# Transformer layer: causal grouped-query attention, normalisations and SiLU-gated feed-forward

A Trainium2 kernel in raw Bass, and a series of changes to it. Each change is traced through the code, then its result is given.

The kernel runs one transformer layer over four batches of 512 tokens, with every engine's program written by hand and ordered by semaphores. In the first phase PE projects Q, K and V tiles, of which those of Q and K are rotated and split into three bf16 parts. `pass1` then makes query-by-key scores for the row maxima, and `pass2` makes key-by-query scores that ScalarE exponentiates into `Pt` for `pv`. The output projection is added into `y`, which is normalised, transposed into `XH` and `XL`, and passed in a second phase through gated feed-forward tiles. The buffers of the second phase reuse the SBUF bytes of the tensors allocated in `first`, so each first write must come after the last reads of the tensors it overlays. Semaphores primed by VectorE count free slots, and steps of eight groups per batch are software-pipelined by lags that `Section` computes.

## The inputs

The reference program's inputs, by name, type and shape:

~~~text
L0_attn_hidden_states: float32 [4, 512, 512]
L0_attn_Wq: float32 [512, 512]
L0_attn_Wk: float32 [128, 512]
L0_attn_Wv: float32 [128, 512]
L0_attn_Wo: float32 [512, 512]
L0_ffn_w1: float32 [1792, 512]
L0_ffn_mean_w1: float32 [1792, 512]
L0_ffn_w2: float32 [512, 1792]
L0_ffn_mean_w2: float32 [512, 1792]
L0_ffn_w3: float32 [1792, 512]
L0_ffn_mean_w3: float32 [1792, 512]
~~~

## The kernel

This version passes the check below. Parts that the changes do not touch are left out, as marked.

~~~python
from contextlib import ExitStack
import numpy as np
import concourse.bass as bass
from concourse import mybir
F32 = mybir.dt.float32
F32R = mybir.dt.float32r
BF16 = mybir.dt.bfloat16
ALU = mybir.AluOpType
ACT = mybir.ActivationFunctionType
AX_X = mybir.AxisListType.X
P = 128
B, S, D = 4, 512, 512
NH, NKV, HD = 32, 8, 16
GH = NH // NKV
F = 1792
KT = D // P
QT = S // P
NT = F // P
SCALE = float(HD) ** -0.5
EPS = 1e-5
MASKED = -3.0e38
ROWS = 6 * HD
Q_PARTS = (0, 0, 1, 1, 0, 2)
K_PARTS = (0, 1, 0, 1, 2, 0)
U1 = [(0, 0, 4), (1, 0, 2), (1, 2, 2)] + [(t, h, 1) for t in (2, 3) for h in range(GH)]
U2 = [(t, h, 1) for t in (0, 1) for h in range(GH)] + [(2, 0, 2), (2, 2, 2), (3, 0, 4)]
NU = len(U1)
LAST2 = [max(n for n, u in enumerate(U2) if u[0] == t) for t in range(QT)]
LAG = 2
NCO = NT
V_TILE, K_TILE = 5, 4
PROJECT = {0: (V_TILE, "cur"), 1: (2, "cur"), 2: (3, "cur"), 4: (0, "nxt"), 5: (K_TILE, "nxt"), 6: (1, "nxt")}
PROJECT_AT = (3, 5, 7, 8)
TURN = {1: 0, 3: 1}
ROPES = {1: 3, 2: 4, 4: 5, 5: 6, 6: 7}
SPLIT_X = {(2, 10): (0, 1), (3, 9): (2,), (3, 10): (3,)}
FIRST = ((K_TILE, 0), (0, 1), (1, 2))
N_ROPE = 5
OUT_STEP = 4
# ... lines 40 to 54 left out
    def __init__(self, b, prev, cur, nxt):
        self.b, self.prev, self.cur, self.nxt = b, prev, cur, nxt
        self.uses = uses(prev, cur, nxt)
        first, full = len(uses(False, True, True)), len(uses(True, True, True))
        if prev and cur and nxt:
            self.g0, self.parity = b * full + (len(FIRST) + first - full), (len(FIRST) + first) % 2
        else:
            self.g0 = len(FIRST) + (first + 2 * full if prev else 0) + (0 if cur else len(uses(True, True, False)))
            self.parity = self.g0 % 2
        assert full % 2 == 0
    def has(self, who):
        return {"prev": self.prev, "cur": self.cur, "nxt": self.nxt}[who]
    def use(self, what, st):
        n = self.uses.get((what, st))
        return None if n is None else (self.g0 + n, (self.parity + n) % 2)
    def behind(self, st, lag):
        g = st - lag
        if g >= 0:
            return (self.b * NKV + g, g) if self.cur else None
        return (self.b * NKV + g, g + NKV) if self.prev else None
    def tile(self, st, lag):
        g = self.behind(st, lag)
        if g is None or g[1] % 2 == 0:
            return None
        d = st - lag
        j = (d - 1) // 2
        return (self.b * KT + j, j % KT, self.b + j // KT)
def split_tile(sec, st):
    k = {0: 0, 1: 1, 3: 2, 4: 3}.get(st)
    return None if k is None or not sec.prev else ((sec.b - 1) * KT + k, k)
class Run:
    def __init__(self, eng, section):
        self.eng, self.section = eng, section
BANKS_P1, BANK_P2, BANK_O, BANK_G = (0, 1, 5), 2, 4, 6
def hold(eng, semaphore, value, passed):
    eng.wait_ge(semaphore, value)
    if not isinstance(value, int):
        eng.sem_inc(passed, 1)
def layer(nc, xt, x, wqkv, wo, wall, cos, sin, ident, identf, mask, out):
    with ExitStack() as top:
        def sem(name):
            return top.enter_context(nc.semaphore(name))
# ... lines 97 to 154 left out
        fchain = sem("fchain")
        var2_out = sem("var2_out")
        std2_out = sem("std2_out")
        shift2_out = sem("shift2_out")
        normed = sem("normed")
        normed_late = sem("normed_late")
        stored = sem("stored")
        passed = sem("passed")
        PS = top.enter_context(nc.psum_tensor("PS", [P, 8, 512], F32))
        y = top.enter_context(nc.sbuf_tensor("y", [P, B * QT, D], F32))
        idf = top.enter_context(nc.sbuf_tensor("idf", [P, P], F32))
        asum = top.enter_context(nc.sbuf_tensor("asum", [P, 3, NCO], F32))
        few = top.enter_context(nc.sbuf_tensor("few", [P, 6, QT], F32))
        csum, coef, sd, mean, shift, rs = (few[:, n] for n in range(6))
        onesf = top.enter_context(nc.sbuf_tensor("onesf", [P, P], F32))
        bnst = top.enter_context(nc.sbuf_tensor("bnst", [P, QT, 6], F32))
        mv = top.enter_context(nc.sbuf_tensor("mv", [P, QT, 2], F32))
        BANK_Y = 4
        PAIRS = NT // 2
        UNITS = 2 * B
        def turn_bank(n):
            return n % 2 + (2 if n >= (B - 1) * KT else 0)
        o_dram = nc.dram_tensor("o_dram", (KT, 2 * GH, 2 * HD, S), F32, kind="Internal").ap()
        inv_dram = nc.dram_tensor("inv_dram", (KT, 2 * GH, S), F32, kind="Internal").ap()
        k_dram = nc.dram_tensor("k_dram", (3, HD, NKV, S), BF16, kind="Internal").ap()
        with ExitStack() as ctx:
            def sb(name, shape, dt):
                return ctx.enter_context(nc.sbuf_tensor(name, shape, dt))
            NC = NH * HD + 2 * NKV * HD
            NM = 3 * GH * QT
            woH, woL = sb("woH", [P, KT, D], F32R), sb("woL", [P, KT, D], F32R)
            idb, mkw = sb("idb", [P, P], BF16), sb("mkw", [P, S], BF16)
            mk = mkw[:, S - P:S]
            Oe = sb("Oe", [P, S], F32)
            Oc = sb("Oc", [P, KT, S], F32)
            den, inv = sb("den", [P, 2 * GH * S // P], F32), sb("inv", [P, 2 * GH * S // P], F32)
            Inv = sb("Inv", [P, S], F32)
            OH, OL = sb("OH", [P, KT, S], F32R), sb("OL", [P, KT, S], F32R)
            negM = sb("negM", [P, 2, GH, QT], F32)
            mp_all = sb("mp", [P, P], BF16)
            mp = mp_all[:, 0:NM].rearrange("p (a h t) -> p a h t", a=3, h=GH)
            mT = sb("mT", [NM, P], BF16)
            with ExitStack() as first:
                def sb1(name, shape, dt):
                    return first.enter_context(nc.sbuf_tensor(name, shape, dt))
                wqH, wqL = sb1("wqH", [P, KT, NC], F32R), sb1("wqL", [P, KT, NC], F32R)
                xH, xL = sb1("xH", [P, KT, S], F32R), sb1("xL", [P, KT, S], F32R)
                xraw = sb1("xraw", [P, 2, S], F32)
                cs, sn = sb1("cs", [P, S], F32), sb1("sn", [P, S], F32)
                vT = sb1("vT", [P, S], F32)
                masked = sb1("masked", [P, 3, S], BF16)
                rp = sb1("rp", [P, 2, S], F32)
                co = sb1("co", [P, 2, 2, 512], F32)
                parts = sb1("parts", [P, 3, S], BF16)
                Qs, Ks = sb1("Qs", [P, NH, S], BF16), sb1("Ks", [P, NKV, S], BF16)
                Pt = sb1("Pt", [P, 2, GH, S], F32)
                V = sb1("V", [P, QT, NKV, 2 * HD], F32)
            XH, XL = sb("XH", [P, KT, B, S], F32R), sb("XL", [P, KT, B, S], F32R)
            Wr, WH, WL = [], [], []
            for i in range(2):
                Wr.append(sb(f"Wr{i}", [P, 3, 2, 512], F32))
                WH.append(sb(f"WH{i}", [P, 3, 512], F32R))
                WL.append(sb(f"WL{i}", [P, 3, 512], F32R))
            sg = sb("sg", [P, 2, S], F32)
            hH, hL = sb("hH", [P, 2, S], F32R), sb("hL", [P, 2, S], F32R)
            hb, hf = sb("hb", [P, S], F32), sb("hf", [P, S], F32)
            raw = Qs[:].rearrange("p h s -> p (h s)").bitcast(F32)
            Q0 = NH * S // 2 - KT * (NC + D)
            raw_q = raw[:, Q0:Q0 + KT * NC].rearrange("p (k n) -> p k n", k=KT)
            raw_o = raw[:, Q0 + KT * NC:].rearrange("p (k n) -> p k n", k=KT)
            def g_bank(parity):
                return PS[:, BANK_G + parity, :]
            def sections(run):
                run.section(Section(0, False, True, True))
                for b in range(1, B - 1):
                    run.section(Section(b, True, True, True))
                run.section(Section(B - 1, True, True, False))
                run.section(Section(B, True, False, False))
            with nc.Block() as block:
                @block.sync
                def _(sp):
                    for k in range(KT):
                        if k < 2:
                            sp.dma_start(xraw[:, k], xt[0, :, k, :]).then_inc(xt_in[k], 16)
                        sp.dma_start(raw_q[:, k], wqkv[:, k]).then_inc(wq_in[k], 16)
                    for k in range(2, KT):
                        sp.wait_ge(xsplit, k - 1)
                        sp.dma_start(xraw[:, k % 2, :], xt[0, :, k, :]).then_inc(xt_in[k % 2], 16)
                    for dst, src in ((cs[:], cos), (sn[:], sin), (idb[:], ident), (mk, mask), (idf[:], identf),
                                     (raw_o, wo)):
                        sp.dma_start(dst, src).then_inc(raw_in, 16)
                    def load(i, par):
                        for t in range(3):
                            sp.dma_start(Wr[par][:, t], wall[t, i]).then_inc(w_in[par], 16)
                    def load_xt(b, k):
                        hold(sp, xsplit, b * KT + k - 1, passed)
                        sp.dma_start(xraw[:, k % 2, :], xt[b, :, k, :]).then_inc(xt_in[k % 2], 16)
                    def load_co(b, c):
                        hold(sp, co_abs, b * NCO + c + 1, passed)
                        sp.dma_start(co[:, c % 2], wall[b, c]).then_inc(co_in[c % 2], 16)
                    def stack_q(i, r, part, done):
                        hold(sp, done, r + 1, passed)
                        for n in range(6):
                            if Q_PARTS[n] == part:
                                sp.dma_start(Qs[HD * n:HD * (n + 1), 8 * i:8 * i + 8, :],
                                             parts[:, part, :]).then_inc(q_in[i], 16)
                    def keep_k(r, part, done):
                        hold(sp, done, r + 1, passed)
                        sp.dma_start(k_dram[part], parts[:, part, :]).then_inc(k_kept, 16)
                    def stack_k(b, half):
                        hold(sp, k_kept, b * 48, passed)
                        h = slice(4 * half, 4 * half + 4)
                        for n in range(6):
                            sp.dma_start(Ks[HD * n:HD * (n + 1), h, :], k_dram[K_PARTS[n], :, h, :]).then_inc(k_in[half], 16)
                    def stacks(tile, b, r, part):
                        done = (hi_out, mid_out, lo_out)[part]
                        if tile == K_TILE and isinstance(r, int) and r == 0:
                            sp.wait_ge(done, 1)
                            for n in range(6):
                                if K_PARTS[n] == part:
                                    sp.dma_start(Ks[HD * n:HD * (n + 1), :, :], parts[:, part, :]).then_inc(k_in[0], 16)
                        elif tile == K_TILE:
                            keep_k(r, part, done)
# ... lines 278 to 281 left out
                    def section(sec):
                        b = sec.b
                        for st in range(NKV):
                            if not sec.cur and st == 0:
                                sp.wait_ge(p2_done, (B * NKV - 2) * NU)
                                load(0, 0)
                            if sec.nxt and st < NCO // 2:
# ... lines 289 to 312 left out
                            if m:
                                hold(sp, g_free, m[0] + 3, passed)
                                h = GH * sec.behind(st, 1)[1]
                                sp.dma_start(Qs[ROWS:ROWS + 3, h:h + GH, :], mT[:]).then_inc(max_in, 16)
                            t = sec.tile(st, 4)
                            if t:
# ... lines 319 to 327 left out
                            t = sec.tile(st, 3)
# ... lines 329 to 339 left out
                            t = sec.tile(st, 4)
# ... lines 341 to 364 left out
                def _(pool):
                    def weight_diff(it, par):
                        pool.wait_ge(w_in[par], (it + 1) * 48)
                        for t in range(3):
                            w = Wr[par][:, t]
                            pool.tensor_tensor(w[:, 0], w[:, 0], w[:, 1], ALU.subtract).then_inc(w_diff, 1)
                    def split_max(g):
                        m = negM[:, g[1] % 2]
                        hold(pool, max_in, g[0] * 16 + 16, passed)
                        hold(pool, p1_free, g[0] * NU + NU + 3, passed)
                        pool.tensor_copy(mp[:, 0], m).then_inc(max_part, 1)
                        pool.wait_ge(max_part, g[0] * 3 + 1)
                        pool.tensor_tensor(m, m, mp[:, 0], ALU.subtract).then_inc(max_part, 1)
                        hold(pool, max_part, g[0] * 3 + 2, passed)
                        pool.tensor_copy(mp[:, 1], m).then_inc(max_part, 1)
                        pool.wait_ge(max_part, g[0] * 3 + 3)
                        pool.tensor_tensor(mp[:, 2], m, mp[:, 1], ALU.subtract).then_inc(max_split, 1)
                    def rope_add(r, n):
                        pool.wait_ge(g_free, n + 3)
                        pool.tensor_tensor(rp[:, 0], rp[:, 0], rp[:, 1], ALU.add).then_inc(added, 1)
                    def remainder(r):
                        pool.wait_ge(hi_out, r + 1)
                        pool.tensor_tensor(rp[:, 1], rp[:, 0], parts[:, 0], ALU.subtract).then_inc(rest, 1)
                    def low(r):
                        pool.wait_ge(mid_out, r + 1)
                        pool.tensor_tensor(parts[:, 2], rp[:, 1], parts[:, 1], ALU.subtract).then_inc(lo_out, 1)
                    def split_x(b, k):
                        pool.wait_ge(xhigh, b * KT + k + 1)
                        pool.tensor_tensor(xL[:, k], xraw[:, k % 2], xH[:, k].bitcast(F32), ALU.subtract
                                           ).then_inc(xsplit, 1)
                    def diff(b, c):
                        pool.wait_ge(co_in[c % 2], (b * (NCO // 2) + c // 2 + 1) * 16)
                        pool.tensor_tensor(co[:, c % 2, 0], co[:, c % 2, 0], co[:, c % 2, 1],
                                           ALU.subtract).then_inc(co_diff, 1)
                    def section(sec):
                        b = sec.b
                        for st in range(NKV):
# ... lines 402 to 412 left out
                            t = sec.tile(st, 5)
# ... lines 414 to 432 left out
                        if sec.prev:
                            pool.wait_ge(std_out, b)
                            pool.tensor_tensor(shift[:], mean[:], rs[:], ALU.mult).then_inc(shift_out, 1)
                    for k in range(KT):
                        split_x(0, k)
# ... lines 438 to 441 left out
                    for b in range(B):
                        pool.wait_ge(std2_out, b + 1)
                        pool.tensor_tensor(shift[:], mean[:], rs[:], ALU.mult).then_inc(shift2_out, 1)
                @block.scalar
                def _(act):
                    def sign(n3, par, t):
                        act.wait_ge(w_diff, n3 + t + 1)
                        act.activation(Wr[par][:, t, 0], Wr[par][:, t, 0], ACT.Sign).then_inc(w_sign, 1)
                    def sigmoid(n, par):
                        act.wait_ge(gu_done, n * 2 + 1)
                        act.wait_ge(h_out, n + 1)
                        act.activation(sg[:, par], PS[:, 2 * par, :], ACT.Sigmoid).then_inc(sig_out, 1)
                    def std(b):
                        act.wait_ge(var2_out, b + 1)
                        act.activation(rs[:], sd[:], ACT.Sqrt).then_inc(std2_out, 1)
                        act.wait_ge(shift2_out, b + 1)
                        for t in range(QT if b < B - 1 else 2):
                            yt = y[:, b * QT + t, :]
                            act.activation(yt, yt, ACT.Identity, bias=shift[:, t:t + 1], scale=rs[:, t:t + 1]
                                           ).then_inc(normed, 1)
                    def pair(it, first, last):
                        for u in range(UNITS):
                            i, b = u // B, u % B
# ... lines 465 to 474 left out
                    def turned_high(n):
                        act.wait_ge(t_done, n + 1)
                        act.activation(XH[:, n % KT, n // KT, :], PS[:, turn_bank(n), :], ACT.Copy).then_inc(t_high, 1)
                    def begin_ffn():
                        sigmoid(0, 0)
                        sigmoid(1, 1)
                    def high(r):
                        act.wait_ge(added, r + 1)
                        act.activation(parts[:, 0], rp[:, 0], ACT.Copy).then_inc(hi_out, 1)
                    def middle(r):
                        act.wait_ge(rest, r + 1)
                        act.activation(parts[:, 1], rp[:, 1], ACT.Copy).then_inc(mid_out, 1)
                    def exp_unit(g, n):
                        t, h, m = U2[n]
                        w = S - P * t
                        act.wait_ge(p2_done, g[0] * NU + n + 1)
                        if h == 0:
                            act.wait_ge(pv_done, g[0] * QT + t + 1)
                        act.activation(Pt[:, t % 2, h:h + m, P * t:S],
                                       PS[:, BANK_P2 + (g[1] * NU + n) % 2, 0:m * w].rearrange("p (m w) -> p m w", m=m),
                                       ACT.Exp, scale=SCALE).then_inc(exped, 1)
                    def o_copy(g):
                        act.wait_ge(pv_done, g[0] * QT + QT + 2)
                        act.wait_ge(o_kept, g[0] * 16 + 16)
                        act.activation(Oe[:], PS[:, BANK_O, :], ACT.Copy).then_inc(o_out, 1)
                    def abs_sum(b, c):
                        act.wait_ge(co_diff, b * NCO + c + 1)
                        act.activation(co[:, c % 2, 1], co[:, c % 2, 0], ACT.Abs,
                                       accum_out=asum[:, b, c:c + 1]).then_inc(co_abs, 1)
                    def section(sec):
                        b = sec.b
                        for st in range(NKV):
# ... lines 507 to 510 left out
                            for n in range(NU):
# ... lines 512 to 527 left out
                                if n == 7 and st == 7 and sec.prev:
                                    act.wait_ge(var_out, b)
                                    act.activation(rs[:], sd[:], ACT.Sqrt).then_inc(std_out, 1)
                                if not sec.cur and st < 2 and n in (2, 4, 6, 8):
                                    turned_high(4 * st + n // 2 - 1)
# ... lines 533 to 566 left out
                def _(dve):
                    flinks = [0, 0]
                    def flink(ins):
                        ins.then_inc(fchain, 1)
                        flinks[1] += 1
                        return flinks[0] + flinks[1]
                    def weights(n3, par, t):
                        dve.wait_ge(w_sign, n3 + t + 1)
                        w = Wr[par][:, t]
                        a = flink(dve.scalar_tensor_tensor(out=w[:, 0], in0=w[:, 0], scalar=coef[:, t:t + 1],
                                                          in1=w[:, 1], op0=ALU.mult, op1=ALU.add))
                        dve.wait_ge(fchain, a)
                        a = flink(dve.tensor_copy(WH[par][:, t], w[:, 0]))
                        dve.wait_ge(fchain, a)
                        dve.tensor_tensor(WL[par][:, t], w[:, 0], WH[par][:, t].bitcast(F32),
                                          ALU.subtract).then_inc(w_out, 1)
                    def silu(n, par):
                        dve.wait_ge(sig_out, n + 1)
                        a = flink(dve.tensor_tensor(hb[:], PS[:, 2 * par, :], sg[:, par], ALU.mult))
                        dve.wait_ge(fchain, a)
                        dve.wait_ge(gu_done, n * 2 + 2)
                        a = flink(dve.tensor_tensor(hf[:], PS[:, 2 * par + 1, :], hb[:], ALU.mult))
                        dve.wait_ge(fchain, a)
                        a = flink(dve.tensor_copy(hH[:, par], hf[:]))
                        dve.wait_ge(fchain, a)
                        dve.tensor_tensor(hL[:, par], hf[:], hH[:, par].bitcast(F32), ALU.subtract).then_inc(h_out, 1)
                    def accumulate(n, b):
                        for t in range(QT):
                            yt = y[:, b * QT + t, :]
                            dve.wait_ge(y_done, n * QT + t + 1)
                            dve.wait_ge(y_free, n * QT + t + 1)
                            dve.tensor_tensor(yt, PS[:, BANK_Y + t, :], yt, ALU.add).then_inc(y_free, 1)
                    def norm(n, b):
                        for t in range(QT):
# ... lines 601 to 610 left out
                        dve.wait_ge(fchain, a)
                        dve.reciprocal(sd[:], sd[:]).then_inc(var2_out, 1)
                        if b == B - 1:
                            dve.wait_ge(std2_out, b + 1)
                            for t in (2, 3):
                                yt = y[:, b * QT + t, :]
                                dve.tensor_scalar(yt, yt, mv[:, t, 0:1], rs[:, t:t + 1], ALU.subtract,
                                                  ALU.mult).then_inc(normed_late, 1)
                    def pair(it, first, last):
                        if not first:
                            flinks[:] = [(it - 1) * FCH_PAIR + FCH_START, 0]
# ... lines 622 to 637 left out
                    FCH_PAIR = 3 * UNITS + 2 * 6
                    FCH_START = 1 + 2 * 3 + 3 + FCH_PAIR
                    def turned_low(n):
                        dve.wait_ge(t_high, n + 1)
                        dve.tensor_tensor(XL[:, n % KT, n // KT, :], PS[:, turn_bank(n), :],
                                          XH[:, n % KT, n // KT, :].bitcast(F32), ALU.subtract).then_inc(t_out, 1)
                    def coefficients():
                        dve.wait_ge(co_abs, 3 * NCO + 2)
                        flink(dve.tensor_reduce(csum[:, 0:3], asum[:], AX_X, ALU.add))
                    def means():
                        dve.wait_ge(coef_ps, 1)
                        dve.tensor_scalar(coef[:, 0:3], PS[:, 0, 0:3], 1.0 / (F * D), None, ALU.mult).then_inc(coef_out, 1)
                        dve.wait_ge(coef_out, 1)
                    def begin_ffn():
                        weights(0, 0, 2)
                        silu(0, 0)
                        silu(1, 1)
                    links = [0, 0]
                    def link(ins):
                        ins.then_inc(chain, 1)
                        links[1] += 1
                        return links[0] + links[1]
                    def high_x(b, k):
                        dve.wait_ge(xt_in[k % 2], (b * 2 + k // 2 + 1) * 16)
                        dve.tensor_copy(xH[:, k, :], xraw[:, k % 2, :]).then_inc(xhigh, 1)
                    def rope_products(r, use, i):
                        ps, half = g_bank(use[1]), P // 2
                        if i == 0:
                            dve.wait_ge(g_done, use[0] + 1)
                            if not isinstance(r, int) or r:
                                dve.wait_ge(lo_out, r)
                            dve.tensor_tensor(rp[:, 0], ps, cs[:], ALU.mult)
                        elif i == 1:
                            dve.tensor_tensor(rp[0:half, 1], ps[half:P, :], sn[0:half, :], ALU.mult)
                        else:
                            dve.tensor_tensor(rp[half:P, 1], ps[0:half, :], sn[half:P, :], ALU.mult).then_inc(g_free, 1)
                    def maxima(g, n):
                        t, h, m = U1[n]
                        w = P * (t + 1)
                        dve.wait_ge(p1_done, g[0] * NU + n + 1)
                        for i in range(m):
                            bank = PS[:, BANKS_P1[(g[1] * NU + n) % 3], i * w:(i + 1) * w]
                            least = dve.tensor_tensor_reduce(masked[:, (g[1] * NU + n) % 3, i * w:(i + 1) * w], bank,
                                                             mkw[:, S - w:S], -1.0, -MASKED,
                                                             ALU.add, ALU.min, negM[:, g[1] % 2, h + i, t:t + 1])
                        least.then_inc(p1_free, 1)
                    def max_copy(g, use):
                        dve.wait_ge(g_done, use[0] + 1)
                        dve.wait_ge(max_in, g[0] * 16 + 16)
                        dve.tensor_copy(mT[:], g_bank(use[1]).bitcast(BF16)[0:NM, 0:P]).then_inc(g_free, 1)
                    def turn_copy(half, use):
                        dve.wait_ge(g_done, use[0] + 1)
                        dve.tensor_copy(V[:, :, 4 * half:4 * half + 4, 0:HD],
                                        g_bank(use[1])[:, 0:2 * P].rearrange("p (t h d) -> p t h d", t=QT, d=HD)
                                        ).then_inc(g_free, 1)
                    def add_out(b, t, use):
                        yt = y[:, b * QT + t, :]
                        if t == 0:
                            dve.wait_ge(xn_in, B * 16)
                        dve.wait_ge(g_done, use[0] + 1)
                        dve.tensor_tensor(yt, g_bank(use[1]), yt, ALU.add).then_inc(g_free, 1)
                    def statistics(b, t, use):
                        yt = y[:, b * QT + t, :]
                        hold(dve, g_free, use[0] + 3, passed)
                        a = link(dve.bn_stats(bnst[:, t], yt))
                        hold(dve, chain, a, passed)
                        a = link(dve.bn_aggr(mv[:, t], bnst[:, t]))
                        if t == QT - 1:
                            dve.wait_ge(chain, a)
                            dve.tensor_scalar(mean[:], mv[:, :, 0], -1.0, None, ALU.mult)
                            a = link(dve.tensor_scalar(sd[:], mv[:, :, 1], EPS, None, ALU.add))
                            dve.wait_ge(chain, a)
                            dve.reciprocal(sd[:], sd[:]).then_inc(var_out, 1)
                    def first_tile(r, n):
                        for i in range(3):
                            rope_products(r, (n, n % 2), i)
                        dve.wait_ge(g_free, n + 3)
                        dve.tensor_tensor(rp[:, 0], rp[:, 0], rp[:, 1], ALU.add).then_inc(added, 1)
                        dve.wait_ge(hi_out, r + 1)
                        dve.tensor_tensor(rp[:, 1], rp[:, 0], parts[:, 0], ALU.subtract).then_inc(rest, 1)
                        dve.wait_ge(mid_out, r + 1)
                        dve.tensor_tensor(parts[:, 2], rp[:, 1], parts[:, 1], ALU.subtract).then_inc(lo_out, 1)
                    CH_SECTION = 2 * QT + 1
                    CH_FIRST = 2 * KT
                    def section(sec):
# ... lines 723 to 728 left out
                        for st in range(NKV):
                            g = (b * NKV + st, st) if sec.cur else None
                            t = sec.tile(st, 4)
# ... lines 732 to 779 left out
                                begin_ffn()
                            if st == NKV - 1 and sec.prev:
                                dve.wait_ge(std_out, b)
                                for t in (2, 3):
                                    yt = y[:, (b - 1) * QT + t, :]
                                    dve.tensor_scalar(yt, yt, mv[:, t, 0:1], rs[:, t:t + 1], ALU.subtract,
                                                      ALU.mult).then_inc(x1_out, 1)
                        assert not full or links[1] == CH_SECTION
                    dve.memset(V[:], 1.0).then_inc(ready0, 1)
                    dve.memset(Ks[:], 1.0).then_inc(ready0, 1)
                    dve.memset(mp_all[:], 0.0).then_inc(ready0, 1)
                    dve.memset(onesf[:], 1.0).then_inc(ready0, 1)
                    dve.memset(mkw[:, 0:S - P], 0.0)
                    for ring in (g_free, exped, pv_done, co_abs, h_out):
                        dve.sem_inc(ring, 2)
                    for ring, free in ((p1_free, 3), (o_out, 1), (o_norm, 1), (o_kept, 16), (max_in, 16), (o_split, 4),
                                       (y_free, 16)):
                        dve.sem_inc(ring, free)
                    for k in range(KT):
                        high_x(0, k)
                        dve.wait_ge(wq_in[k], 16)
                        a = link(dve.tensor_copy(wqH[:, k], raw_q[:, k]))
                        dve.wait_ge(chain, a)
                        dve.tensor_tensor(wqL[:, k], raw_q[:, k], wqH[:, k].bitcast(F32), ALU.subtract).then_inc(wsplit, 1)
                    dve.wait_ge(raw_in, 6 * 16)
                    dve.wait_ge(wsplit, KT)
                    for n, (_, r) in enumerate(FIRST):
                        first_tile(r, n)
                    sections(Run(dve, section))
                    pair(0, True, False)
                    with dve.Fori(1, PAIRS - 1) as it:
                        pair(it, False, False)
                    pair(PAIRS - 1, False, True)
                @block.tensor
                def _(pe):
                    def three(dst, stH, stL, moH, moL, k, n):
                        pe.matmul(dst, stH, moH, start=(k == 0), stop=False)
                        pe.matmul(dst, stH, moL, start=False, stop=False)
                        return pe.matmul(dst, stL, moH, start=False, stop=(k == n - 1))
                    def gate_up(n, n3, par, wpar, b):
                        pe.wait_ge(h_out, n + 1)
                        for t in range(2):
                            pe.wait_ge(w_out, n3 + t + 1)
                            for k in range(KT):
                                c = slice(P * k, P * (k + 1))
                                m = three(PS[:, 2 * par + t, :], WH[wpar][:, t, c], WL[wpar][:, t, c],
                                          XH[:, k, b, :], XL[:, k, b, :], k, KT)
                            m.then_inc(gu_done, 1)
                    def down(n, n3, par, wpar):
                        pe.wait_ge(h_out, n + 3)
                        pe.wait_ge(w_out, n3 + 3)
                        for t in range(QT):
                            pe.wait_ge(y_free, n * QT + t + 13)
                            c = slice(P * t, P * (t + 1))
                            three(PS[:, BANK_Y + t, :], hH[:, par, c], hL[:, par, c], WH[wpar][:, 2], WL[wpar][:, 2],
                                  0, 1).then_inc(y_done, 1)
                    def pair(it, first, last):
                        for u in range(UNITS):
                            i, n, v = u // B, it * UNITS + u, u + 1
# ... lines 839 to 847 left out
                    def turn_x1(n):
                        k, b = n % KT, n // KT
                        for t in range(QT):
                            m = pe.transpose(PS[:, turn_bank(n), P * t:P * (t + 1)], y[:, b * QT + t, P * k:P * (k + 1)],
                                             idf[:])
                        m.then_inc(t_done, 1)
                    def turn_early(n):
                        if n >= 2:
                            pe.wait_ge(t_out, n - 1)
                        turn_x1(n)
                    def turn_last():
                        pe.wait_ge(h_out, 4)
                        pe.wait_ge(x1_out, B * QT)
                        for n in range((B - 1) * KT, B * KT):
                            pe.wait_ge(t_out, n - 1)
                            turn_x1(n)
                        pe.wait_ge(t_out, B * KT)
                    def begin_ffn():
                        pe.wait_ge(t_out, (B - 1) * KT)
                        gate_up(0, 0, 0, 0, 0)
                        pe.wait_ge(exped, B * NKV * NU + 2)
                        gate_up(1, 0, 1, 0, 1)
                    def project(b, tile, use, k):
                        if k == 0:
                            pe.wait_ge(g_free, use[0] + 1)
                        pe.wait_ge(xsplit, b * KT + k + 1)
                        c = slice(P * tile, P * (tile + 1))
                        m = three(g_bank(use[1]), wqH[:, k, c], wqL[:, k, c], xH[:, k], xL[:, k], k, KT)
                        if k == KT - 1:
                            m.then_inc(g_done, 1)
                    def turn(half, use, v_use):
                        hold(pe, g_free, use[0] + 1, passed)
                        hold(pe, g_free, v_use + 3, passed)
                        rows = slice(64 * half, 64 * half + 64)
                        for t in range(QT):
                            m = pe.transpose(g_bank(use[1])[:, 64 * t:64 * (t + 1)], vT[rows, P * t:P * (t + 1)],
                                             idf[rows, rows])
                        m.then_inc(g_done, 1)
                    def pass1(g, n):
                        t, h0, m = U1[n]
                        w = P * (t + 1)
                        bank = PS[:, BANKS_P1[(g[1] * NU + n) % 3], :]
                        pe.wait_ge(p1_free, g[0] * NU + n + (3 if g[1] + n == 0 else 1))
                        for i in range(m):
                            last = pe.matmul(bank[:, i * w:(i + 1) * w], Qs[0:ROWS, GH * g[1] + h0 + i, P * t:P * (t + 1)],
                                             Ks[0:ROWS, g[1], 0:w], start=True, stop=True)
                        last.then_inc(p1_done, 1)
                    def max_transpose(g, use):
                        pe.wait_ge(max_split, g[0] + 1)
                        pe.wait_ge(g_free, use[0] + 1)
                        pe.transpose(g_bank(use[1]).bitcast(BF16)[:, 0:P], mp_all[:], idb[:]).then_inc(g_done, 1)
                    def pass2(g, n):
                        t, h0, m = U2[n]
                        w = S - P * t
                        bank = PS[:, BANK_P2 + (g[1] * NU + n) % 2, :]
                        pe.wait_ge(exped, g[0] * NU + n + 1)
                        if n == 0:
                            pe.wait_ge(max_in, g[0] * 16 + 32)
                        for i in range(m):
                            pe.matmul(bank[:, i * w:(i + 1) * w], Ks[0:ROWS + 3, g[1], P * t:P * (t + 1)],
                                      Qs[0:ROWS + 3, GH * g[1] + h0 + i, P * t:S], start=True, stop=False)
                            last = pe.matmul(bank[:, i * w:i * w + P], mk, idb[:], start=False, stop=True)
                        last.then_inc(p2_done, 1)
                    def pv(g, t):
                        if t == 0:
                            pe.wait_ge(o_out, g[0] + 1)
                        pe.wait_ge(exped, g[0] * NU + LAST2[t] + 3)
                        for h in range(GH):
                            last = pe.matmul(PS[32 * h:32 * (h + 1), BANK_O, P * t:S], V[:, t, g[1], :],
                                             Pt[:, t % 2, h, P * t:S], start=(t == 0), stop=(t == QT - 1),
                                             tile_position=(0, 32 * h))
                        last.then_inc(pv_done, 1)
                    def project_out(b, t, use, k):
                        if k == 0:
                            pe.wait_ge(g_free, use[0] + 1)
                            if t == 0:
                                pe.wait_ge(wsplit, 2 * KT)
                        pe.wait_ge(o_split, b * KT + k + 5)
                        c = slice(P * t, P * (t + 1))
                        m = three(g_bank(use[1]), OH[:, k, c], OL[:, k, c], woH[:, k], woL[:, k], k, KT)
                        if k == KT - 1:
                            m.then_inc(g_done, 1)
                    def section(sec):
                        b = sec.b
                        for st in range(NKV):
# ... lines 933 to 942 left out
                            for n in range(NU):
# ... lines 944 to 954 left out
                                if not sec.cur and st < 2 and n in (2, 4, 6, 8):
                                    m = 4 * st + n // 2 - 1
                                    if m == 0:
                                        pe.wait_ge(p1_free, B * NKV * NU + 3)
                                        pe.wait_ge(x1_out, (B - 1) * QT)
                                    turn_early(m)
# ... lines 961 to 973 left out
                            if not sec.cur and st == 1:
                                pe.wait_ge(fchain, 1)
                                pe.wait_ge(t_out, 2 * KT)
                                pe.matmul(PS[:, 0, 0:3], onesf[:], csum[:, 0:3], start=True, stop=True).then_inc(coef_ps, 1)
                            if not sec.cur and st == 2:
                                pe.wait_ge(coef_out, 1)
# ... lines 980 to 1007 left out
    def up(w):
        return w.reshape(NT, P, KT, P).transpose(0, 3, 2, 1).reshape(NT, P, D)
    def down(w):
        return w.T.reshape(NT, P, D)
# ... lines 1012 to 1014 left out
def constants():
    inv = (1.0 / 10000.0 ** (np.arange(0, HD, 2, dtype=np.float32) / HD)).astype(np.float32)
    ang = np.outer(np.arange(S, dtype=np.float32), inv).astype(np.float32)
    rows = np.repeat(ang.T, 8, axis=0)
    cos = np.concatenate([np.cos(rows), np.cos(rows)], axis=0)
    sin = np.concatenate([-np.sin(rows), np.sin(rows)], axis=0)
    return {"cos": cos.astype(np.float32), "sin": sin.astype(np.float32),
            "ident": np.eye(P, dtype=np.float32).astype(mybir.dt.np(BF16)), "identf": np.eye(P, dtype=np.float32),
            "mask": np.where(np.tri(P, dtype=bool), np.float32(0), np.float32(MASKED)).astype(mybir.dt.np(BF16))}
_ORDER = ("xt", "x", "wqkv", "wo", "wall", "cos", "sin", "ident", "identf", "mask")
def kernel(**inputs):
    from concourse import bacc
    from concourse.bass_utils import run_bass_kernel_spmd
    arrays = {**lay_out({k: np.asarray(v) for k, v in inputs.items()}), **constants()}
    arrays = {k: np.ascontiguousarray(arrays[k]) for k in _ORDER}
    nc = bacc.Bacc("TRN2", target_bir_lowering=False, num_devices=1)
    args = [nc.dram_tensor(k, a.shape, mybir.dt.from_np(a.dtype), kind="ExternalInput").ap() for k, a in arrays.items()]
    out = nc.dram_tensor("out", (B, P, QT, D), F32, kind="ExternalOutput").ap()
    layer(nc, *args, out)
    r = run_bass_kernel_spmd(nc, [arrays], core_ids=[0])
    return r.results[0]["out"].transpose(0, 2, 1, 3).reshape(B, S, D)
~~~

## The check

Each version is built for the chip and then run in the instruction-level simulator with its race detector on. The run must end, and the outputs must be finite and agree with the reference within bounds. A version can fail by a data race (a PSUM bank conflict among them), a semaphore race, a deadlock, NaN or inf, wrong values, a read of memory that it has not written, or a refusal by the build. The simulator fills memory that was never written with NaN and refuses most reads of bytes that still belong to an earlier tile.

## Change 1, to the kernel above

~~~diff
--- before.py
+++ after.py
@@ -169,6 +169,10 @@
         onesf = top.enter_context(nc.sbuf_tensor("onesf", [P, P], F32))
         bnst = top.enter_context(nc.sbuf_tensor("bnst", [P, QT, 6], F32))
         mv = top.enter_context(nc.sbuf_tensor("mv", [P, QT, 2], F32))
+        sd = top.enter_context(nc.sbuf_tensor("sd", [P, QT], F32))
+        mean = top.enter_context(nc.sbuf_tensor("mean", [P, QT], F32))
+        shift = top.enter_context(nc.sbuf_tensor("shift", [P, QT], F32))
+        rs = top.enter_context(nc.sbuf_tensor("rs", [P, QT], F32))
         BANK_Y = 4
         PAIRS = NT // 2
         UNITS = 2 * B
@@ -183,8 +187,7 @@
             NC = NH * HD + 2 * NKV * HD
             NM = 3 * GH * QT
             woH, woL = sb("woH", [P, KT, D], F32R), sb("woL", [P, KT, D], F32R)
-            idb, mkw = sb("idb", [P, P], BF16), sb("mkw", [P, S], BF16)
-            mk = mkw[:, S - P:S]
+            idb = sb("idb", [P, P], BF16)
             Oe = sb("Oe", [P, S], F32)
             Oc = sb("Oc", [P, KT, S], F32)
             den, inv = sb("den", [P, 2 * GH * S // P], F32), sb("inv", [P, 2 * GH * S // P], F32)
@@ -202,6 +205,8 @@
                 xraw = sb1("xraw", [P, 2, S], F32)
                 cs, sn = sb1("cs", [P, S], F32), sb1("sn", [P, S], F32)
                 vT = sb1("vT", [P, S], F32)
+                mkw = sb1("mkw", [P, S], BF16)
+                mk = mkw[:, S - P:S]
                 masked = sb1("masked", [P, 3, S], BF16)
                 rp = sb1("rp", [P, 2, S], F32)
                 co = sb1("co", [P, 2, 2, 512], F32)
~~~

It gives `sd`, `mean`, `shift` and `rs` tensors of their own beside `few`, and moves `mkw`, with its view `mk`, from the outer scope into `first`. Two things are to be checked: whether every `pass2` read of `mk` is over before `turned_low` writes the part of `XL` laid over `mkw`, and whether `Pt` and `V` at their new offsets are dead when `sg`, `hb` and `hf` are written.

Counted from the start of `wqH`, the tensors up to `vT` take 51200 bytes per partition, so `mkw` lies at 51200 to 52224. `XL` starts at 32768, and `XL[:, 2, 1, :]`, 4608 floats in, starts at 51200; `turned_low(6)` writes it. With `LAG = 2`, step 1 of the last section serves the last group, whose eleven `pass2` units each end by reading `mk`.

In that step's `for n in range(NU)`, `turn_early(6)` is issued at `n` 6. Its `t_done` releases `turned_high(6)`, and `turned_low(6)` waits for the resulting `t_high` of 7. Neither these waits nor `pe.wait_ge(t_out, n - 1)` count `p2_done`. PE matmuls complete in program order, so turn 6 says nothing of units 7 to 10. They can still be reading `mk` while VectorE overwrites it.

`Pt` now spans 111616 to 128000 and `V` 128000 to 132096, under `sg`, `hb` and `hf`. Those are first written behind `gate_up(0, 0, 0, 0, 0)`, which follows PE's wait for `t_out` 12. `turned_low(6)` is the seventh increment, so the race on `mkw` is met first.

Verdict: it fails with a data race.

Result: the version failed with a data race.

~~~text
RaceCondition: Single-core race (core 0)
WRITE(XL) without proper synchronization with prior op READ(mkw) which is PE instruction #2548, but this WRITE is only synchronized with PE instructions through #2538.
Prior Instruction I-8861 :  PE Matmult out=[dt.float32@PS_set+1792:[[4096, 128], [1, 128]]] in=[dt.bfloat16@idb_set:[[128, 128], [1, 128]], dt.bfloat16@mkw_set+384:[[512, 128], [1, 128]]] start_tensor_calc=False stop_tensor_calc=True tile_size=(128, 128) tile_position=(0, 0)  update:S[p2_done]++1
Current Instruction I-4134 : DVE TensorTensor wait:S[t_high]>=7 out=[dt.float32r@XL_set+4608:[[8192, 128], [1, 512]]] in=[dt.float32@PS_set:[[4096, 128], [1, 512]], dt.float32@XH_set+4608:[[8192, 128], [1, 512]]] op=AluOpType.subtract  update:S[t_out]++1
~~~

## Change 2, to the kernel above

~~~diff
--- before.py
+++ after.py
@@ -889,8 +889,9 @@
                         bank = PS[:, BANKS_P1[(g[1] * NU + n) % 3], :]
                         pe.wait_ge(p1_free, g[0] * NU + n + (3 if g[1] + n == 0 else 1))
                         for i in range(m):
-                            last = pe.matmul(bank[:, i * w:(i + 1) * w], Qs[0:ROWS, GH * g[1] + h0 + i, P * t:P * (t + 1)],
-                                             Ks[0:ROWS, g[1], 0:w], start=True, stop=True)
+                            pe.matmul(bank[:, i * w:(i + 1) * w], Qs[0:ROWS, GH * g[1] + h0 + i, P * t:P * (t + 1)],
+                                      Ks[0:ROWS, g[1], 0:w], start=True, stop=False)
+                            last = pe.matmul(bank[:, (i + 1) * w - P:(i + 1) * w], idb[:], mk[:], start=False, stop=True)
                         last.then_inc(p1_done, 1)
                     def max_transpose(g, use):
                         pe.wait_ge(max_split, g[0] + 1)
~~~

In `pass1` it adds, after each score matmul, a second matmul of `idb` and `mk` that accumulates onto the last P columns of that head's block. Two things are to be checked: whether that matmul adds the mask in query-by-key orientation onto the diagonal block alone, and whether `maxima`, which adds `mkw` too, takes the right finite minimum into `negM`.

`pass1` puts queries on partitions and keys 0 to `w` on columns, with `w = P * (t + 1)`. The added product is `idb` transposed times `mk`, which is `mk`: row q, column k, zero where `np.tri` holds, else `MASKED`. It lands on columns `(i + 1) * w - P` to `(i + 1) * w`, keys from `P * t`, the diagonal block. The head's own matmul has just set the written bits there, so `start=False` adds. By the Trainium skill's PSUM page, the next head's `start=True` clears bits and no data, and this head is then finished. The `Ks` read here descends from `first_tile`, behind `dve.wait_ge(raw_in, 6 * 16)`, so `mk` and `idb` have landed.

`maxima` adds `mkw` again. Allowed scores gain only zeros. Masked ones reach about -6.0e38, past fp32, and the scale -1.0 makes them plus infinity. `ALU.min` starts at `-MASKED`, 3.0e38, and every query keeps its own key, so `negM` takes a finite negated allowed score. Infinities stay in the scratch `masked`. `p1_done` still rises once per unit, on the later matmul.

Verdict: it passes the check.

Result: the version passed the check.

## Change 3, on top of change 2

This one passes the check and is taken as given; a later change starts from it.

~~~diff
--- before.py
+++ after.py
@@ -164,11 +164,15 @@
         y = top.enter_context(nc.sbuf_tensor("y", [P, B * QT, D], F32))
         idf = top.enter_context(nc.sbuf_tensor("idf", [P, P], F32))
         asum = top.enter_context(nc.sbuf_tensor("asum", [P, 3, NCO], F32))
-        few = top.enter_context(nc.sbuf_tensor("few", [P, 6, QT], F32))
-        csum, coef, sd, mean, shift, rs = (few[:, n] for n in range(6))
+        csum = top.enter_context(nc.sbuf_tensor("csum", [P, 4], F32))
+        coef = top.enter_context(nc.sbuf_tensor("coef", [P, 4], F32))
         onesf = top.enter_context(nc.sbuf_tensor("onesf", [P, P], F32))
         bnst = top.enter_context(nc.sbuf_tensor("bnst", [P, QT, 6], F32))
         mv = top.enter_context(nc.sbuf_tensor("mv", [P, QT, 2], F32))
+        sd = top.enter_context(nc.sbuf_tensor("sd", [P, QT], F32))
+        mean = top.enter_context(nc.sbuf_tensor("mean", [P, QT], F32))
+        shift = top.enter_context(nc.sbuf_tensor("shift", [P, QT], F32))
+        rs = top.enter_context(nc.sbuf_tensor("rs", [P, QT], F32))
         BANK_Y = 4
         PAIRS = NT // 2
         UNITS = 2 * B
@@ -183,14 +187,14 @@
             NC = NH * HD + 2 * NKV * HD
             NM = 3 * GH * QT
             woH, woL = sb("woH", [P, KT, D], F32R), sb("woL", [P, KT, D], F32R)
-            idb, mkw = sb("idb", [P, P], BF16), sb("mkw", [P, S], BF16)
-            mk = mkw[:, S - P:S]
+            idb, mk = sb("idb", [P, P], BF16), sb("mk", [P, P], BF16)
             Oe = sb("Oe", [P, S], F32)
             Oc = sb("Oc", [P, KT, S], F32)
             den, inv = sb("den", [P, 2 * GH * S // P], F32), sb("inv", [P, 2 * GH * S // P], F32)
             Inv = sb("Inv", [P, S], F32)
             OH, OL = sb("OH", [P, KT, S], F32R), sb("OL", [P, KT, S], F32R)
             negM = sb("negM", [P, 2, GH, QT], F32)
+            negR = sb("negR", [P, GH, QT], F32)
             mp_all = sb("mp", [P, P], BF16)
             mp = mp_all[:, 0:NM].rearrange("p (a h t) -> p a h t", a=3, h=GH)
             mT = sb("mT", [NM, P], BF16)
@@ -202,7 +206,6 @@
                 xraw = sb1("xraw", [P, 2, S], F32)
                 cs, sn = sb1("cs", [P, S], F32), sb1("sn", [P, S], F32)
                 vT = sb1("vT", [P, S], F32)
-                masked = sb1("masked", [P, 3, S], BF16)
                 rp = sb1("rp", [P, 2, S], F32)
                 co = sb1("co", [P, 2, 2, 512], F32)
                 parts = sb1("parts", [P, 3, S], BF16)
@@ -240,7 +243,7 @@
                     for k in range(2, KT):
                         sp.wait_ge(xsplit, k - 1)
                         sp.dma_start(xraw[:, k % 2, :], xt[0, :, k, :]).then_inc(xt_in[k % 2], 16)
-                    for dst, src in ((cs[:], cos), (sn[:], sin), (idb[:], ident), (mk, mask), (idf[:], identf),
+                    for dst, src in ((cs[:], cos), (sn[:], sin), (idb[:], ident), (mk[:], mask), (idf[:], identf),
                                      (raw_o, wo)):
                         sp.dma_start(dst, src).then_inc(raw_in, 16)
                     def load(i, par):
@@ -374,11 +377,11 @@
                         hold(pool, p1_free, g[0] * NU + NU + 3, passed)
                         pool.tensor_copy(mp[:, 0], m).then_inc(max_part, 1)
                         pool.wait_ge(max_part, g[0] * 3 + 1)
-                        pool.tensor_tensor(m, m, mp[:, 0], ALU.subtract).then_inc(max_part, 1)
+                        pool.tensor_tensor(negR[:], m, mp[:, 0], ALU.subtract).then_inc(max_part, 1)
                         hold(pool, max_part, g[0] * 3 + 2, passed)
-                        pool.tensor_copy(mp[:, 1], m).then_inc(max_part, 1)
+                        pool.tensor_copy(mp[:, 1], negR[:]).then_inc(max_part, 1)
                         pool.wait_ge(max_part, g[0] * 3 + 3)
-                        pool.tensor_tensor(mp[:, 2], m, mp[:, 1], ALU.subtract).then_inc(max_split, 1)
+                        pool.tensor_tensor(mp[:, 2], negR[:], mp[:, 1], ALU.subtract).then_inc(max_split, 1)
                     def rope_add(r, n):
                         pool.wait_ge(g_free, n + 3)
                         pool.tensor_tensor(rp[:, 0], rp[:, 0], rp[:, 1], ALU.add).then_inc(added, 1)
@@ -675,12 +678,9 @@
                         t, h, m = U1[n]
                         w = P * (t + 1)
                         dve.wait_ge(p1_done, g[0] * NU + n + 1)
-                        for i in range(m):
-                            bank = PS[:, BANKS_P1[(g[1] * NU + n) % 3], i * w:(i + 1) * w]
-                            least = dve.tensor_tensor_reduce(masked[:, (g[1] * NU + n) % 3, i * w:(i + 1) * w], bank,
-                                                             mkw[:, S - w:S], -1.0, -MASKED,
-                                                             ALU.add, ALU.min, negM[:, g[1] % 2, h + i, t:t + 1])
-                        least.then_inc(p1_free, 1)
+                        dve.tensor_reduce(negM[:, g[1] % 2, h:h + m, t],
+                                          PS[:, BANKS_P1[(g[1] * NU + n) % 3], 0:m * w].rearrange("p (m w) -> p m w", m=m),
+                                          AX_X, ALU.max, negate=True).then_inc(p1_free, 1)
                     def max_copy(g, use):
                         dve.wait_ge(g_done, use[0] + 1)
                         dve.wait_ge(max_in, g[0] * 16 + 16)
@@ -789,7 +789,6 @@
                     dve.memset(Ks[:], 1.0).then_inc(ready0, 1)
                     dve.memset(mp_all[:], 0.0).then_inc(ready0, 1)
                     dve.memset(onesf[:], 1.0).then_inc(ready0, 1)
-                    dve.memset(mkw[:, 0:S - P], 0.0)
                     for ring in (g_free, exped, pv_done, co_abs, h_out):
                         dve.sem_inc(ring, 2)
                     for ring, free in ((p1_free, 3), (o_out, 1), (o_norm, 1), (o_kept, 16), (max_in, 16), (o_split, 4),
@@ -907,7 +906,7 @@
                         for i in range(m):
                             pe.matmul(bank[:, i * w:(i + 1) * w], Ks[0:ROWS + 3, g[1], P * t:P * (t + 1)],
                                       Qs[0:ROWS + 3, GH * g[1] + h0 + i, P * t:S], start=True, stop=False)
-                            last = pe.matmul(bank[:, i * w:i * w + P], mk, idb[:], start=False, stop=True)
+                            last = pe.matmul(bank[:, i * w:i * w + P], mk[:], idb[:], start=False, stop=True)
                         last.then_inc(p2_done, 1)
                     def pv(g, t):
                         if t == 0:
~~~

## Change 4, on top of change 3

~~~diff
--- before.py
+++ after.py
@@ -164,8 +164,8 @@
         y = top.enter_context(nc.sbuf_tensor("y", [P, B * QT, D], F32))
         idf = top.enter_context(nc.sbuf_tensor("idf", [P, P], F32))
         asum = top.enter_context(nc.sbuf_tensor("asum", [P, 3, NCO], F32))
-        csum = top.enter_context(nc.sbuf_tensor("csum", [P, 4], F32))
-        coef = top.enter_context(nc.sbuf_tensor("coef", [P, 4], F32))
+        few = top.enter_context(nc.sbuf_tensor("few", [P, 6, QT], F32))
+        csum, coef, sd, mean, shift, rs = (few[:, n] for n in range(6))
         onesf = top.enter_context(nc.sbuf_tensor("onesf", [P, P], F32))
         bnst = top.enter_context(nc.sbuf_tensor("bnst", [P, QT, 6], F32))
         mv = top.enter_context(nc.sbuf_tensor("mv", [P, QT, 2], F32))
~~~

It replaces the tensors `csum` and `coef` by rows of a new tensor `few`, in an assignment that also names `sd`, `mean`, `shift` and `rs`. Two things are to be checked: whether the later assignments leave those four names on their own tensors at every use, and whether `csum` and `coef`, as rows of `few`, have the shape and disjoint bytes that `coefficients`, `means` and `weights` need.

The six-name assignment binds `sd`, `mean`, `shift` and `rs` to rows 2 to 5 of `few`. After `mv`, the version it starts from allocates four [P, QT] tensors and binds those names again. Only `onesf`, `bnst` and `mv` stand between. The engine functions are defined later inside `layer` and look names up when called, so `statistics`, the `ACT.Sqrt` operations and the `shift` products all use the separate tensors.

`csum` is row 0, bytes 0 to 15 of `few`, and `coef` row 1, bytes 16 to 31; each is [P, 4], because QT is 4. `coefficients` writes `csum[:, 0:3]` and raises `fchain`; PE waits for it before its matmul. `means` waits for `coef_ps`, writes `coef[:, 0:3]` and waits for `coef_out` before `weights` takes `coef[:, t:t + 1]`.

`few` belongs to `top`, so no second-phase buffer lies over it. Its 96 bytes replace 32, and the printed allocations come to 211848 bytes per partition against about 208 KiB usable, about 212,800. Both phases' buffers move together, so their overlaps stay as they were.

Verdict: it passes the check.

Result: the version passed the check.

## Change 5, to the kernel above

~~~diff
--- before.py
+++ after.py
@@ -169,6 +169,10 @@
         onesf = top.enter_context(nc.sbuf_tensor("onesf", [P, P], F32))
         bnst = top.enter_context(nc.sbuf_tensor("bnst", [P, QT, 6], F32))
         mv = top.enter_context(nc.sbuf_tensor("mv", [P, QT, 2], F32))
+        sd = top.enter_context(nc.sbuf_tensor("sd", [P, QT], F32))
+        mean = top.enter_context(nc.sbuf_tensor("mean", [P, QT], F32))
+        shift = top.enter_context(nc.sbuf_tensor("shift", [P, QT], F32))
+        rs = top.enter_context(nc.sbuf_tensor("rs", [P, QT], F32))
         BANK_Y = 4
         PAIRS = NT // 2
         UNITS = 2 * B
~~~

It allocates separate tensors for `sd`, `mean`, `shift` and `rs` after `few`, so that these names no longer refer to rows of `few`. Two things are to be checked: whether every writer and reader of the four names on VectorE, ScalarE and GpSimd uses the new tensors with the same shape, and whether SBUF has room for them beside everything else allocated.

The four names are bound to rows 2 to 5 of `few`, then bound again to [P, QT] F32 tensors before any engine function is defined. `statistics` writes `mean[:]` and `sd[:]` on VectorE and raises `var_out`. ScalarE waits for it, takes the square root into `rs[:]` and raises `std_out`. GpSimd waits for that and multiplies `mean[:]` by `rs[:]` into `shift[:]`. The closing normalisation uses the same names behind `var2_out`, `std2_out` and `shift2_out`. Each row was [P, 4] and so is each tensor, so `rs[:, t:t + 1]` remains one value per partition. `csum` and `coef` stay on rows 0 and 1.

The printed allocations in `top` and the outer scope take 81416 bytes per partition, and each of the two phases 131072 on top, 212488 in all. Four tensors of 16 bytes make 212552. The Trainium skill's SBUF page gives about 208 KiB usable; taken as about 212,800, roughly 200 bytes remain. The new tensors stand before both phases, so every overlap between `first` and the second phase keeps its relative offsets, and nothing overlays the tensors in `top`.

Verdict: it passes the check.

Result: the version passed the check.
